# Placement of the per-step K and V scratch loads in the interleaved attention and projection schedule

A Trainium2 kernel in Tile, reviewed for correctness before it was run.

## The reference

~~~python
import numpy as np
import jax
import jax.numpy as jnp
def _softmax(x, axis=-1):
    return jax.nn.softmax(x, axis=axis)
def _gelu(x):
    return jax.nn.gelu(x, approximate=True)
def _silu(x):
    return jax.nn.silu(x)
def _sigmoid(x):
    return jax.nn.sigmoid(x)
def _layernorm(x, axis=-1, eps=1e-05):
    m = jnp.mean(x, axis=axis, keepdims=True)
    v = jnp.var(x, axis=axis, keepdims=True)
    return (x - m) / jnp.sqrt(v + eps)
def _scatter_add(tgt, idx, src, axis=0):
    return tgt.at[idx].add(src)
def _segment_sum(src, seg, n):
    return jax.ops.segment_sum(src, seg, n)
kernel_name = 'mk_xattn_seq_d2_seqx_r2_f949a3'
def setup_inputs(seed: int=0):
    np.random.seed(seed)
    _w = jnp.asarray
    def _rec_inputs():
        import jax
        import jax.numpy as jnp
        _rk = jax.random.key(seed)
        x = -0.0001108 + 0.9999 * jax.random.normal(jax.random.fold_in(_rk, 1), (8, 100, 640), jnp.float32)
        _lenS = 100 - jax.random.randint(jax.random.fold_in(_rk, 7), (8,), 0, max(1, 100 // 4) + 1, jnp.int32)
        _lenS2 = 722 - jax.random.randint(jax.random.fold_in(_rk, 8), (8,), 0, max(1, 722 // 4) + 1, jnp.int32)
        _ctx_2048P = jax.random.normal(jax.random.fold_in(_rk, 11), (8, 16, 1024), jnp.float32)
        _ctx_2048c = jax.random.dirichlet(jax.random.fold_in(_rk, 511), 0.3 * jnp.ones((16,), jnp.float32), (8, 722))
        _ctx_2048t = jnp.einsum('bsk,bkd->bsd', _ctx_2048c, _ctx_2048P)
        _ctx_2048t = _ctx_2048t * jax.lax.rsqrt(jnp.mean(jnp.square(_ctx_2048t)) + 1e-12) * 0.953939
        ctx_2048 = -0.000395056 + 1.00006 * (_ctx_2048t + 0.3 * jax.random.normal(jax.random.fold_in(_rk, 611), (8, 722, 1024), jnp.float32))
        fside_S_0 = jax.random.uniform(jax.random.fold_in(_rk, 12), (100,), jnp.float32, 0.0, 0.999707)
        return (x, ctx_2048, fside_S_0)
    x, ctx_2048, fside_S_0 = _rec_inputs()
    def _L0_xattn_setup():
        import jax, jax.numpy as jnp
        import numpy as np
        NUM_HEADS = 20
        TEXT_LEN = 77
        IP_SCALE = 1.0
        def _attend(q, k, v, sm_scale):
            scores = jnp.einsum('bhsd,bhld->bhsl', q, k) * sm_scale
            probs = jax.nn.softmax(scores, axis=-1)
            return jnp.einsum('bhsl,bhld->bhsd', probs, v)
        def _split_heads(x, h):
            b, s, c = x.shape
            return x.reshape(b, s, h, c // h).transpose(0, 2, 1, 3)
        def _merge_heads(x):
            b, h, s, d = x.shape
            return x.transpose(0, 2, 1, 3).reshape(b, s, h * d)
        key = jax.random.key(seed)
        ks = jax.random.split(key, 8)
        B, S, C, CC, L = (8, 2048, 640, 1024, TEXT_LEN + 4)
        sd_q = 1.0 / np.sqrt(C)
        sd_kv = 1.0 / np.sqrt(CC)
        return {'hidden_states': jax.random.normal(ks[0], (B, S, C), jnp.float32), 'encoder_hidden_states': jax.random.normal(ks[1], (B, L, CC), jnp.float32), 'Wq': jax.random.normal(ks[2], (C, C), jnp.float32) * sd_q, 'Wk': jax.random.normal(ks[3], (C, CC), jnp.float32) * sd_kv, 'Wv': jax.random.normal(ks[4], (C, CC), jnp.float32) * sd_kv, 'Wk_ip': jax.random.normal(ks[5], (C, CC), jnp.float32) * sd_kv, 'Wv_ip': jax.random.normal(ks[6], (C, CC), jnp.float32) * sd_kv, 'Wo': jax.random.normal(ks[7], (C, C), jnp.float32) * sd_q, 'bo': jnp.zeros((C,), jnp.float32)}
    _L0_xattn_all = _L0_xattn_setup()
    _L0_xattn_in = {k: v for k, v in _L0_xattn_all.items() if k in ('Wq', 'Wk', 'Wv', 'Wk_ip', 'Wv_ip', 'Wo', 'bo')}
    del _L0_xattn_all
    def _L1_xattn_setup():
        import jax, jax.numpy as jnp
        import numpy as np
        import math
        HEADS = 20
        NUM_TOKENS = 4
        SEM_SCALE = 0.5
        IP_SCALE = 1.0
        TEXT_LEN = 77
        def _split_heads(x, B, H, D):
            return x.reshape(B, -1, H, D).transpose(0, 2, 1, 3)
        key = jax.random.key(seed)
        ks = jax.random.split(key, 10)
        B, S, C, CD = (4, 2048, 640, 1024)
        def g(k, shape, std=1.0):
            return jax.random.normal(k, shape, dtype=jnp.float32) * std
        return {'hidden_states': g(ks[0], (B, S, C)), 'encoder_hidden_states': g(ks[1], (B, TEXT_LEN + NUM_TOKENS, CD)), 'spatial_mask': jax.random.uniform(ks[2], (S,), dtype=jnp.float32), 'Wq': g(ks[3], (C, C), 1.0 / math.sqrt(C)), 'Wk': g(ks[4], (CD, C), 1.0 / math.sqrt(CD)), 'Wv': g(ks[5], (CD, C), 1.0 / math.sqrt(CD)), 'Wk_ip': g(ks[6], (CD, C), 1.0 / math.sqrt(CD)), 'Wv_ip': g(ks[7], (CD, C), 1.0 / math.sqrt(CD)), 'Wout': g(ks[8], (C, C), 1.0 / math.sqrt(C)), 'bout': jnp.zeros((C,), dtype=jnp.float32)}
    _L1_xattn_all = _L1_xattn_setup()
    _L1_xattn_in = {k: v for k, v in _L1_xattn_all.items() if k in ('Wq', 'Wk', 'Wv', 'Wk_ip', 'Wv_ip', 'Wout', 'bout')}
    del _L1_xattn_all
    return {'x': x, 'ctx_2048': ctx_2048, 'fside_S_0': fside_S_0, 'L0_xattn_Wq': _L0_xattn_in['Wq'], 'L0_xattn_Wk': _L0_xattn_in['Wk'], 'L0_xattn_Wv': _L0_xattn_in['Wv'], 'L0_xattn_Wk_ip': _L0_xattn_in['Wk_ip'], 'L0_xattn_Wv_ip': _L0_xattn_in['Wv_ip'], 'L0_xattn_Wo': _L0_xattn_in['Wo'], 'L0_xattn_bo': _L0_xattn_in['bo'], 'L1_xattn_Wq': _L1_xattn_in['Wq'], 'L1_xattn_Wk': _L1_xattn_in['Wk'], 'L1_xattn_Wv': _L1_xattn_in['Wv'], 'L1_xattn_Wk_ip': _L1_xattn_in['Wk_ip'], 'L1_xattn_Wv_ip': _L1_xattn_in['Wv_ip'], 'L1_xattn_Wout': _L1_xattn_in['Wout'], 'L1_xattn_bout': _L1_xattn_in['bout']}
def reference(x, ctx_2048, fside_S_0, L0_xattn_Wq, L0_xattn_Wk, L0_xattn_Wv, L0_xattn_Wk_ip, L0_xattn_Wv_ip, L0_xattn_Wo, L0_xattn_bo, L1_xattn_Wq, L1_xattn_Wk, L1_xattn_Wv, L1_xattn_Wk_ip, L1_xattn_Wv_ip, L1_xattn_Wout, L1_xattn_bout):
    import jax
    import jax.numpy as jnp
    def _L0_xattn_ref(hidden_states, encoder_hidden_states, Wq, Wk, Wv, Wk_ip, Wv_ip, Wo, bo):
        import jax, jax.numpy as jnp
        import numpy as np
        NUM_HEADS = 20
        TEXT_LEN = 77
        IP_SCALE = 1.0
        def _attend(q, k, v, sm_scale):
            scores = jnp.einsum('bhsd,bhld->bhsl', q, k) * sm_scale
            probs = jax.nn.softmax(scores, axis=-1)
            return jnp.einsum('bhsl,bhld->bhsd', probs, v)
        def _split_heads(x, h):
            b, s, c = x.shape
            return x.reshape(b, s, h, c // h).transpose(0, 2, 1, 3)
        def _merge_heads(x):
            b, h, s, d = x.shape
            return x.transpose(0, 2, 1, 3).reshape(b, s, h * d)
        residual = hidden_states
        B, S, C = hidden_states.shape
        H = NUM_HEADS
        D = C // H
        sm_scale = 1.0 / jnp.sqrt(jnp.asarray(D, hidden_states.dtype))
        text = encoder_hidden_states[:, :TEXT_LEN, :]
        ip = encoder_hidden_states[:, TEXT_LEN:, :]
        q = _split_heads(hidden_states @ Wq.T, H)
        k = _split_heads(text @ Wk.T, H)
        v = _split_heads(text @ Wv.T, H)
        out_text = _merge_heads(_attend(q, k, v, sm_scale))
        k_ip = _split_heads(ip @ Wk_ip.T, H)
        v_ip = _split_heads(ip @ Wv_ip.T, H)
        out_ip = _merge_heads(_attend(q, k_ip, v_ip, sm_scale))
        out = out_text + IP_SCALE * out_ip
        out = out @ Wo.T + bo
        return out + residual
    def _L1_xattn_ref(hidden_states, encoder_hidden_states, spatial_mask, Wq, Wk, Wv, Wk_ip, Wv_ip, Wout, bout):
        import jax, jax.numpy as jnp
        import numpy as np
        import math
        HEADS = 20
        NUM_TOKENS = 4
        SEM_SCALE = 0.5
        IP_SCALE = 1.0
        TEXT_LEN = 77
        def _split_heads(x, B, H, D):
            return x.reshape(B, -1, H, D).transpose(0, 2, 1, 3)
        B, S, C = hidden_states.shape
        D = C // HEADS
        scale = 1.0 / math.sqrt(D)
        residual = hidden_states
        text = encoder_hidden_states[:, :TEXT_LEN]
        ip = encoder_hidden_states[:, TEXT_LEN:]
        q = hidden_states @ Wq
        k_text = text @ Wk
        v_text = text @ Wv
        q_h = _split_heads(q, B, HEADS, D)
        k_h = _split_heads(k_text, B, HEADS, D)
        v_h = _split_heads(v_text, B, HEADS, D)
        logits = jnp.einsum('bhqd,bhkd->bhqk', q_h, k_h) * scale
        probs = jax.nn.softmax(logits, axis=-1)
        text_out = jnp.einsum('bhqk,bhkd->bhqd', probs, v_h)
        text_out = text_out.transpose(0, 2, 1, 3).reshape(B, S, C)
        ip_k = ip @ Wk_ip
        ip_v = ip @ Wv_ip
        ip_k_h = _split_heads(ip_k, B, HEADS, D)
        ip_v_h = _split_heads(ip_v, B, HEADS, D)
        scores = jnp.einsum('bhqd,bhkd->bhqk', q_h, ip_k_h) * scale
        text_probs = jax.nn.softmax(jnp.einsum('bqc,bkc->bqk', q, k_text) * scale, axis=-1)
        q_sem = jnp.einsum('bqk,bkc->bqc', text_probs, text)
        sem = jnp.einsum('bqc,bnc->bqn', q_sem, ip) * scale
        sem = jax.lax.stop_gradient(sem)
        fused = scores + SEM_SCALE * sem[:, None, :, :]
        ip_probs = jax.nn.softmax(fused, axis=-1)
        ip_probs = ip_probs * spatial_mask[None, None, :, None]
        ip_out = jnp.einsum('bhqk,bhkd->bhqd', ip_probs, ip_v_h)
        ip_out = ip_out.transpose(0, 2, 1, 3).reshape(B, S, C)
        hs = text_out + IP_SCALE * ip_out
        out = hs @ Wout + bout
        out = out + residual
        return out
    x = _L0_xattn_ref(x, ctx_2048, L0_xattn_Wq, L0_xattn_Wk, L0_xattn_Wv, L0_xattn_Wk_ip, L0_xattn_Wv_ip, L0_xattn_Wo, L0_xattn_bo)
    x = _L1_xattn_ref(x, ctx_2048, fside_S_0, L1_xattn_Wq, L1_xattn_Wk, L1_xattn_Wv, L1_xattn_Wk_ip, L1_xattn_Wv_ip, L1_xattn_Wout, L1_xattn_bout)
    return x
_drawn_inputs = setup_inputs
def setup_inputs(seed=0):
    import zlib
    import numpy as np
    out = dict(_drawn_inputs(seed))
    spreads = {'L0_xattn_bo': (0.0, 0.1), 'L1_xattn_bout': (0.0, 0.1)}
    factors = {}
    for name, (base, spread) in spreads.items():
        noise = np.random.default_rng([zlib.crc32(name.encode()), seed]).standard_normal(out[name].shape)
        drawn = base * np.exp(spread * noise) if base else spread * noise
        out[name] = jnp.asarray(drawn.astype(out[name].dtype))
    for name, factor in factors.items():
        out[name] = (out[name] * factor).astype(out[name].dtype)
    return out
~~~

## The kernel before

This version produced NaN or inf:

~~~text
NonfiniteError: k_d2_94 has 17024 nan elements, 20.62015503875969%
~~~

~~~python
import math
from contextlib import ExitStack
import concourse.bass as bass
import concourse.tile as tile
from concourse import mybir
from concourse.masks import make_identity
from concourse._compat import with_exitstack
F32 = mybir.dt.float32
AF = mybir.ActivationFunctionType
ALU = mybir.AluOpType
AX = mybir.AxisListType
P = 128
B = 8
S = 100
C = 640
CC = 1024
NT = 77
NI = 645
NL = NI - 5 * P
NK = NI + NT
KA = 512
KB = NK - KA
H = 20
D = C // H
NC_ = C // P
NCC = CC // P
NTAIL = NL + NT
SCALE = 1.0 / math.sqrt(D)
SEM_SCALE = 0.5
NU = 2 * B
HC = C // 2
HK = NCC // 2
NB = 5
BLOCKS = [(j * P, (j + 1) * P if j < NB - 1 else NI) for j in range(NB)]
NX = NI - (NB - 1) * P
BIG = [(0, 256), (256, 512), (512, NI)]
PAIRS = [(2 * i, 2 * i + 1) for i in range(NU // 2 - 1)]
GROUPS = [list(p) for p in PAIRS] + [[NU - 2], [NU - 1]]
@with_exitstack
def two_layer_xattn(
    ctx: ExitStack,
    tc: tile.TileContext,
    x_t: bass.AP,
    ip_t: bass.AP,
    text_t: bass.AP,
    left_t: bass.AP,
    text_n: bass.AP,
    mask: bass.AP,
    bias: bass.AP,
    wq: list,
    wkt: list,
    wvt: list,
    wki: list,
    wvi: list,
    wo: list,
    out: bass.AP,
):
    nc = tc.nc
    PSUM = bass.MemoryType.PSUM
    const = ctx.enter_context(tc.tile_pool(name="const", bufs=1))
    wpool = ctx.enter_context(tc.tile_pool(name="w", bufs=1))
    cpool = ctx.enter_context(tc.tile_pool(name="ctx", bufs=2))
    dram = ctx.enter_context(tc.tile_pool(name="scratch", bufs=1, space=bass.MemoryType.DRAM))
    kt_d = [[dram.tile([P, B * NT], F32, tag=f"kt{l}_{c}", name=f"kt_d{l}_{c}") for c in range(NC_)] for l in range(2)]
    vt_d = [dram.tile([B * NT, C], F32, tag=f"vt{l}", name=f"vt_d{l}") for l in range(2)]
    vl_d = [dram.tile([B * NL, C], F32, tag=f"vl{l}", name=f"vl_d{l}") for l in range(2)]
    x1_d = [dram.tile([P, 2, NC_, S], F32, tag=f"x1_{g}", name=f"x1_d{g}") for g in range(B // 2)]
    q_d = [
        [dram.tile([P, 2, NC_, S], F32, tag=f"q{l}_{g}", name=f"q_d{l}_{g}") for g in range(B // 2)] for l in range(2)
    ]
    k_d = [dram.tile([P, NC_, NI], F32, tag=f"k_{u}", name=f"k_d{u}") for u in range(NU)]
    v_d = [dram.tile([NB * P, C], F32, tag=f"v_{u}", name=f"v_d{u}") for u in range(NU)]
    g_d = [dram.tile([NT, NI], F32, tag=f"g_{b}", name=f"g_d{b}") for b in range(B)]
    ident = const.tile([P, P], F32, tag="ident", name="ident")
    make_identity(nc, ident)
    bias_sb = const.tile([P, 2, NC_], F32, tag="bias", name="bias_sb")
    mask_sb = const.tile([S, 2], F32, tag="mask", name="mask_sb")
    nc.vector.memset(mask_sb[:, 0:1], 1.0)
    def load_rows(pool, src, n, tag, name, bufs):
        tiles = []
        for k in range(n):
            t = pool.tile([P, C], F32, tag=tag, name=f"{name}_{k}", bufs=bufs)
            nc.sync.dma_start(t, src[k * P : (k + 1) * P, :])
            tiles.append(t)
        return tiles
    evac_turn = [0]
    def evac(dst, src):
        evac_turn[0] ^= 1
        if evac_turn[0]:
            nc.scalar.copy(dst, src)
        else:
            nc.vector.tensor_copy(dst, src)
    W = {}
    def load_quarters(kind, src, n):
        rows = src.rearrange("(k p) n -> p k n", p=P)
        for i in range(2):
            for j in range(2):
                load_quarter(kind, rows, n, i, j)
    def load_quarter(kind, rows, n, i, j):
        t = wpool.tile([P, HK, n], F32, tag=f"w{kind}{i}{j}", name=f"w{kind}{i}{j}")
        nc.sync.dma_start(t, rows[:, HK * i : HK * (i + 1), n * j : n * (j + 1)])
        W[kind, f"b{i + 1}{j + 1}"] = t
    def weight_sums(kind, n):
        b11, b12, b21, b22 = (W[kind, f"b{x}"] for x in ("11", "12", "21", "22"))
        t2, t3, t4 = (wpool.tile([P, HK, n], F32, tag=f"w{kind}t{x}", name=f"w{kind}t{x}") for x in (2, 3, 4))
        nc.vector.tensor_tensor(t3, b22, b12, ALU.subtract)
        nc.vector.tensor_tensor(b12, b12, b11, ALU.subtract)
        nc.vector.tensor_tensor(t2, b22, b12, ALU.subtract)
        nc.vector.tensor_tensor(t4, b21, t2, ALU.subtract)
        W[kind, "t1"], W[kind, "t2"], W[kind, "t3"], W[kind, "t4"] = b12, t2, t3, t4
    def load_wv(l):
        load_quarters("v", wvi[l], HC)
        weight_sums("v", HC)
    def load_wk(l):
        load_quarters("k", wki[l], 2 * P)
        weight_sums("k", 2 * P)
        W["k", 4] = wpool.tile([P, NCC, P], F32, tag="wk4", name=f"wk4_{l}")
        nc.sync.dma_start(W["k", 4], wki[l].rearrange("(k p) n -> p k n", p=P)[:, :, 4 * P :])
    def load_x(us, n0, n1):
        n = n1 - n0
        if len(us) == 2:
            t = cpool.tile([P, 2, NCC, NX], F32, tag="x", name=f"x_{us[0]}_{n0}")
            for i, u in enumerate(us):
                nc.sync.dma_start(t[:, i, :, :n], ip_t[u % B].rearrange("k p n -> p k n")[:, :, n0:n1])
        else:
            t = cpool.tile([P, NCC, 2 * NX], F32, tag="x", name=f"x_{us[0]}_{n0}")
            nc.sync.dma_start(t[:, :, :n], ip_t[us[0] % B].rearrange("k p n -> p k n")[:, :, n0:n1])
        return t
    with ExitStack() as es:
        fp = es.enter_context(tc.tile_pool(name="first", bufs=1))
        ps_f = es.enter_context(tc.tile_pool(name="ps_first", bufs=3, space=PSUM))
        xt = fp.tile([P, B, NC_, S], F32, tag="x", name="xt")
        wq0 = []
        nc.sync.dma_start(xt, x_t)
        for k in range(NC_):
            wq0 += load_rows(fp, wq[0][k * P : (k + 1) * P, :], 1, "wq", f"wq0_{k}", NC_)
        text_sb, wkt0 = [], []
        for k in range(NCC):
            t = fp.tile([P, B * NT], F32, tag="text", name=f"text_{k}", bufs=NCC)
            nc.sync.dma_start(t, text_t[k])
            text_sb.append(t)
            wkt0 += load_rows(fp, wkt[0][k * P : (k + 1) * P, :], 1, "wt", f"wkt0_{k}", 12)
        left_sb = fp.tile([P, NCC, B * NL], F32, tag="left", name="left_sb")
        nc.sync.dma_start(left_sb, left_t)
        nc.sync.dma_start(bias_sb, bias.rearrange("l p c -> p l c"))
        nc.sync.dma_start(mask_sb[:, 1:2], mask)
        for c in range(NC_):
            ps = ps_f.tile([P, 1024], F32, tag="f", name=f"psq_{c}")
            for g in range(2):
                for k in range(NC_):
                    nc.tensor.matmul(
                        ps[:, g * 512 : g * 512 + 4 * S],
                        lhsT=wq0[k][:, c * P : (c + 1) * P],
                        rhs=xt[:, 4 * g : 4 * g + 4, k, :],
                        start=(k == 0),
                        stop=(k == NC_ - 1),
                    )
            t = fp.tile([P, B * S], F32, tag="q", name=f"q0_{c}", bufs=2)
            nc.scalar.activation(
                t.rearrange("p (g n) -> p g n", g=2),
                ps.rearrange("p (g n) -> p g n", g=2)[:, :, : 4 * S],
                AF.Copy,
                scale=SCALE,
            )
            for g in range(B // 2):
                nc.gpsimd.dma_start(
                    q_d[0][g][:, :, c, :], t[:, 2 * g * S : 2 * (g + 1) * S].rearrange("p (b s) -> p b s", s=S)
                )
        def text_k(l, w):
            half = B * NT // 2
            for c in range(NC_):
                ps = ps_f.tile([P, 1024], F32, tag="f", name=f"pskt_{l}_{c}")
                for g in range(2):
                    for k in range(NCC):
                        nc.tensor.matmul(
                            ps[:, g * 512 : g * 512 + half],
                            lhsT=w[k][:, c * P : (c + 1) * P],
                            rhs=text_sb[k][:, g * half : (g + 1) * half],
                            start=(k == 0),
                            stop=(k == NCC - 1),
                        )
                t = fp.tile([P, C], F32, tag="ev", name=f"kt_{l}_{c}", bufs=3)
                evac(
                    t[:, : 2 * half].rearrange("p (g n) -> p g n", g=2),
                    ps.rearrange("p (g n) -> p g n", g=2)[:, :, :half],
                )
                nc.gpsimd.dma_start(kt_d[l][c], t[:, : 2 * half])
        def rows_by_weights(lhs, w, m, name, dst):
            ps = ps_f.tile([P, 1024], F32, tag="f", name=f"ps{name}")
            for g in range(2):
                for k in range(NCC):
                    nc.tensor.matmul(
                        ps[:m, g * 512 : g * 512 + 320],
                        lhsT=lhs[k],
                        rhs=w[k][:, g * 320 : (g + 1) * 320],
                        start=(k == 0),
                        stop=(k == NCC - 1),
                    )
            t = fp.tile([P, C], F32, tag="ev", name=name, bufs=3)
            evac(
                t[:m].rearrange("p (g n) -> p g n", g=2),
                ps.rearrange("p (g n) -> p g n", g=2)[:m, :, :320],
            )
            nc.gpsimd.dma_start(dst, t[:m])
        def text_v(l, w):
            for r in range(0, B * NT, P):
                m = min(P, B * NT - r)
                rows_by_weights([t[:, r : r + m] for t in text_sb], w, m, f"vt_{l}_{r}", vt_d[l][r : r + m, :])
        def left_v(l, w):
            rows_by_weights([left_sb[:, k, :] for k in range(NCC)], w, B * NL, f"vl_{l}", vl_d[l])
        def wt(src, name):
            return load_rows(fp, src, NCC, "wt", name, 12)
        with tc.manual_schedule(engines={mybir.EngineType.PE}):
            wvt0 = wt(wvt[0], "wvt0")
            text_k(0, wkt0)
            text_v(0, wvt0)
            wkt1 = wt(wkt[1], "wkt1")
            text_k(1, wkt1)
            wvt1 = wt(wvt[1], "wvt1")
            text_v(1, wvt1)
            left_v(0, wt(wvi[0], "wl0"))
            left_v(1, wt(wvi[1], "wl1"))
            load_wv(0)
            load_wk(0)
    ps_sc = ctx.enter_context(tc.tile_pool(name="ps_sc", bufs=1, space=PSUM))
    ps_pt = ctx.enter_context(tc.tile_pool(name="ps_pt", bufs=2, space=PSUM))
    ps_pj = ctx.enter_context(tc.tile_pool(name="ps_pj", bufs=2, space=PSUM))
    spool = ctx.enter_context(tc.tile_pool(name="sums", bufs=1))
    opool = ctx.enter_context(tc.tile_pool(name="made", bufs=2))
    kpool = ctx.enter_context(tc.tile_pool(name="k", bufs=2))
    vpool = ctx.enter_context(tc.tile_pool(name="v", bufs=2))
    tpool = ctx.enter_context(tc.tile_pool(name="tail", bufs=2))
    ppool = ctx.enter_context(tc.tile_pool(name="p", bufs=2))
    stat = ctx.enter_context(tc.tile_pool(name="stat", bufs=3))
    one = ctx.enter_context(tc.tile_pool(name="one", bufs=1))
    ks, vs, qs_, vts, sems, texts, kt5 = {}, {}, {}, {}, {}, {}, {}
    group_of = {u: (g, us.index(u)) for g, us in enumerate(GROUPS) for u in us}
    hsg, resg = {}, {}
    def load_q(u):
        l, b = divmod(u, B)
        t = tpool.tile([P, NC_, S], F32, tag="q", name=f"q_{u}")
        nc.sync.dma_start(t, q_d[l][b // 2][:, b % 2])
        qs_[u] = t
    def load_vt(u):
        l, b = divmod(u, B)
        t = tpool.tile([NTAIL, C], F32, tag="vt", name=f"vt_{u}")
        nc.sync.dma_start(t[:NL], vl_d[l][b * NL : (b + 1) * NL, :])
        nc.sync.dma_start(t[NL:], vt_d[l][b * NT : (b + 1) * NT, :])
        vts[u] = t
    def load_kv(u, c):
        l, b = divmod(u, B)
        t = kpool.tile([P, NK], F32, tag="k", name=f"k_{u}_{c}")
        nc.sync.dma_start(t[:, :NI], k_d[u][:, c, :])
        nc.sync.dma_start(t[:, NI:], kt_d[l][c][:, b * NT : (b + 1) * NT])
        ks[u, c] = t
        t = vpool.tile([P, NB, P], F32, tag="v", name=f"v_{u}_{c}")
        nc.sync.dma_start(t, v_d[u].rearrange("(j p) n -> p j n", p=P)[:, :, c * P : (c + 1) * P])
        vs[u, c] = t
    def load_sem(u):
        b = u % B
        t = one.tile([P, NC_, NT], F32, tag="kt5", name=f"kt5_{u}")
        for c in range(NC_):
            nc.sync.dma_start(t[:, c, :], kt_d[1][c][:, b * NT : (b + 1) * NT])
        kt5[u] = t
        t = one.tile([NT, NI], F32, tag="g", name=f"g_{u}")
        nc.sync.dma_start(t, g_d[b])
        texts[u] = t
    def load_res(g):
        us = GROUPS[g]
        l, b = divmod(us[0], B)
        t = one.tile([P, 2, NC_, S], F32, tag="res", name=f"res_{g}")
        n = len(us)
        if l == 0:
            nc.sync.dma_start(t[:, :n], x_t[:, b : b + n])
        else:
            nc.sync.dma_start(t[:, :n], x1_d[b // 2][:, b % 2 : b % 2 + n])
        resg[g] = t
    def product_ps(name):
        return ps_pj.tile([P, 512], F32, tag="pj", name=name)
    def seven(name, product, area):
        c11, c12, c21, c22 = area
        ps = {}
        n = c11.free_size()
        def flat(which):
            a = ps[which][:, :n]
            return a if len(c11.shape) == 2 else a.rearrange("p (r n) -> p r n", r=c11.shape[1])
        def first():
            ps["a"] = product_ps(f"{name}_a")
            product(ps["a"], 1, False)
            nc.scalar.copy(c11, flat("a"))
        def sixth():
            ps["b"] = product_ps(f"{name}_b")
            product(ps["b"], 6, False)
            nc.vector.tensor_tensor(c12, flat("b"), c11, ALU.add)
        def second():
            product(ps["a"], 2, True)
            nc.scalar.copy(c11, flat("a"))
        def seventh():
            ps["c"] = product_ps(f"{name}_c")
            product(ps["c"], 7, False)
            nc.vector.tensor_tensor(c21, flat("c"), c12, ALU.add)
        def fifth():
            ps["d"] = product_ps(f"{name}_d")
            product(ps["d"], 5, False)
            nc.vector.tensor_tensor(c22, flat("d"), c21, ALU.add)
        def fourth():
            ps["e"] = product_ps(f"{name}_e")
            product(ps["e"], 4, False)
            nc.vector.tensor_tensor(c21, flat("e"), c21, ALU.add)
        def third():
            product(ps["d"], 3, True)
            nc.vector.tensor_tensor(c12, flat("d"), c12, ALU.add)
        return [first, sixth, second, seventh, fifth, fourth, third]
    WHICH = {1: "b11", 2: "b21", 3: "b22", 4: "t4", 5: "t1", 6: "t2", 7: "t3"}
    def pair_tasks(us):
        l = us[0] // B
        tasks, xs = [], {}
        if l:
            text = {}
            def load_text():
                text[0] = one.tile([P, NCC, 2 * NT], F32, tag="textt", name=f"textt_{us[0]}")
                b = us[0] % B
                nc.sync.dma_start(text[0], text_t.rearrange("k p n -> p k n")[:, :, b * NT : (b + 2) * NT])
            tasks.append((0.0, load_text))
        for j, (n0, n1) in enumerate(BLOCKS):
            n = n1 - n0
            sums, vo, ko = {}, {}, {}
            def begin(j=j, n=n, sums=sums, vo=vo, ko=ko):
                if j == 0:
                    xs[0] = load_x(us, *BLOCKS[0])
                if j + 1 < NB:
                    xs[j + 1] = load_x(us, *BLOCKS[j + 1])
                x = xs[j][:, :, :, :n]
                t = spool.tile([P, 4, HK, NX], F32, tag="s", name=f"s_{us[0]}_{j}")
                a11, a12, a21, a22 = (x[:, i, HK * h : HK * (h + 1)] for i in range(2) for h in range(2))
                s1, s2, s3, s4 = (t[:, i, :, :n] for i in range(4))
                nc.vector.tensor_tensor(s1, a21, a22, ALU.add)
                nc.vector.tensor_tensor(s2, s1, a11, ALU.subtract)
                nc.vector.tensor_tensor(s3, a11, a21, ALU.subtract)
                nc.vector.tensor_tensor(s4, a12, s2, ALU.subtract)
                sums.update({1: a11, 2: a12, 3: s4, 4: a22, 5: s1, 6: s2, 7: s3})
                vo[0] = opool.tile([P, 2, C], F32, tag="vo", name=f"vo_{us[0]}_{j}")
                ko[0] = opool.tile([P, 2, NC_, NX], F32, tag="ko", name=f"ko_{us[0]}_{j}")
            def last_k(j=j, n=n, ko=ko):
                ps = product_ps(f"psk4_{us[0]}_{j}")
                for k in range(NCC):
                    nc.tensor.matmul(
                        ps[:, : 2 * n], lhsT=W["k", 4][:, k, :], rhs=xs[j][:, :, k, :n],
                        start=(k == 0), stop=(k == NCC - 1),
                    )
                nc.scalar.copy(ko[0][:, :, 4, :n], ps[:, : 2 * n].rearrange("p (i n) -> p i n", i=2))
            def text_by_image(i, j=j, n0=n0, n=n):
                ps = ps_pt.tile([P, 512], F32, tag="pt", name=f"psg_{us[i]}_{j}")
                for k in range(NCC):
                    nc.tensor.matmul(
                        ps[:NT, :n], lhsT=text[0][:, k, i * NT : (i + 1) * NT], rhs=xs[j][:, i, k, :n],
                        start=(k == 0), stop=(k == NCC - 1),
                    )
                t = one.tile([NT, NX], F32, tag="gst", name=f"gst_{us[i]}_{j}", bufs=2)
                nc.scalar.copy(t[:, :n], ps[:NT, :n])
                nc.sync.dma_start(g_d[us[i] % B][:, n0 : n0 + n], t[:, :n])
            def v_product(ps, which, go_on, sums=sums):
                for k in range(HK):
                    nc.tensor.matmul(
                        ps[:, :HC], lhsT=sums[which][:, k, :P], rhs=W["v", WHICH[which]][:, k, :],
                        start=(k == 0 and not go_on), stop=(k == HK - 1), skip_group_check=True,
                    )
            def k_product(ps, which, go_on, sums=sums, n=n):
                for r in range(2):
                    for k in range(HK):
                        nc.tensor.matmul(
                            ps[:, r * n : (r + 1) * n],
                            lhsT=W["k", WHICH[which]][:, k, r * P : (r + 1) * P], rhs=sums[which][:, k, :],
                            start=(r == 0 and k == 0 and not go_on), stop=(k == HK - 1), skip_group_check=True,
                        )
            def v_step(i, j=j, vo=vo, made={}, v_product=v_product):
                if i == 0:
                    o = vo[0]
                    made[j] = seven(
                        f"psv_{us[0]}_{j}", v_product, (o[:, 0, :HC], o[:, 0, HC:], o[:, 1, :HC], o[:, 1, HC:])
                    )
                made[j][i]()
                if i == 6:
                    for h, u in enumerate(us):
                        nc.sync.dma_start(v_d[u][j * P : (j + 1) * P, :], vo[0][:, h])
            def k_step(i, j=j, n0=n0, n=n, ko=ko, made={}, k_product=k_product):
                if i == 0:
                    o = ko[0]
                    made[j] = seven(
                        f"psk_{us[0]}_{j}", k_product,
                        tuple(o[:, h, 2 * m : 2 * m + 2, :n] for h in range(2) for m in range(2)),
                    )
                made[j][i]()
                if i == 6:
                    for h, u in enumerate(us):
                        nc.sync.dma_start(k_d[u][:, :, n0 : n0 + n], ko[0][:, h, :, :n])
            tasks.append((0.0, begin))
            tasks.append((3.6, last_k))
            if l:
                tasks += [(1.8, lambda i=i, f=text_by_image: f(i)) for i in range(2)]
            tasks += [(2.15, lambda i=i, f=v_step: f(i)) for i in range(7)]
            tasks += [(1.8, lambda i=i, f=k_step: f(i)) for i in range(7)]
        return tasks
    def single_tasks(u, cs, halves, with_text=False):
        tasks, xs, text = [], {}, {}
        def quarter(kind, k, h):
            return W[kind, f"b{k // HK + 1}{h + 1}"][:, k % HK]
        for m, (n0, n1) in enumerate(BIG):
            n = n1 - n0
            def begin(m=m):
                if m == 0:
                    xs[0] = load_x((u,), *BIG[0])
                    if with_text:
                        b = u % B
                        text[0] = one.tile([P, NCC, 2 * NT], F32, tag="textt", name=f"textt_{u}")
                        nc.sync.dma_start(
                            text[0][:, :, :NT], text_t.rearrange("k p n -> p k n")[:, :, b * NT : (b + 1) * NT]
                        )
                if m + 1 < len(BIG):
                    xs[m + 1] = load_x((u,), *BIG[m + 1])
            def k_one(c, m=m, n0=n0, n=n):
                ps = product_ps(f"psk1_{u}_{c}_{m}")
                for k in range(NCC):
                    w = W["k", 4][:, k] if c == 4 else quarter("k", k, c // 2)[:, c % 2 * P : (c % 2 + 1) * P]
                    nc.tensor.matmul(
                        ps[:, :n], lhsT=w, rhs=xs[m][:, k, :n], start=(k == 0), stop=(k == NCC - 1)
                    )
                t = opool.tile([P, 256], F32, tag="ko", name=f"ko1_{u}_{c}_{m}")
                nc.scalar.copy(t[:, :n], ps[:, :n])
                nc.sync.dma_start(k_d[u][:, c, n0 : n0 + n], t[:, :n])
            def v_one(j, h, m=m, n0=n0):
                ps = product_ps(f"psv1_{u}_{j}_{h}")
                at = j * P - n0
                for k in range(NCC):
                    nc.tensor.matmul(
                        ps[:, :HC], lhsT=xs[m][:, k, at : at + P], rhs=quarter("v", k, h),
                        start=(k == 0), stop=(k == NCC - 1),
                    )
                t = opool.tile([P, HC], F32, tag="vo", name=f"vo1_{u}_{j}_{h}")
                nc.scalar.copy(t, ps[:, :HC])
                nc.sync.dma_start(v_d[u][j * P : (j + 1) * P, h * HC : (h + 1) * HC], t)
            def text_one(m=m, n0=n0, n=n):
                ps = ps_pt.tile([P, 512], F32, tag="pt", name=f"psg_{u}_{m}")
                for k in range(NCC):
                    nc.tensor.matmul(
                        ps[:NT, :n], lhsT=text[0][:, k, :NT], rhs=xs[m][:, k, :n],
                        start=(k == 0), stop=(k == NCC - 1),
                    )
                t = one.tile([NT, 2 * NX], F32, tag="gst", name=f"gst_{u}_{m}", bufs=2)
                nc.scalar.copy(t[:, :n], ps[:NT, :n])
                nc.sync.dma_start(g_d[u % B][:, n0 : n0 + n], t[:, :n])
            tasks.append((0.0, begin))
            tasks += [(0.0137 * n, lambda c=c, f=k_one: f(c)) for c in cs]
            tasks += [(4.3, lambda j=j, h=h, f=v_one: f(j, h)) for j in range(n0 // P, n1 // P) for h in halves]
            if with_text:
                tasks.append((0.0137 * n, text_one))
        return tasks
    sem_state = {}
    def sem_logits(u):
        ps = ps_pt.tile([P, 512], F32, tag="pt", name=f"psm1_{u}")
        for c in range(NC_):
            nc.tensor.matmul(
                ps[:S, :NT], lhsT=qs_[u][:, c, :], rhs=kt5[u][:, c, :], start=(c == 0), stop=(c == NC_ - 1)
            )
        st = stat.tile([S, 3], F32, tag="sst", name=f"sst_{u}", bufs=2)
        tp = one.tile([S, NT], F32, tag="tp", name=f"tp_{u}")
        nc.vector.tensor_reduce(st[:, 0:1], ps[:S, :NT], AX.X, ALU.max, negate=True)
        nc.scalar.activation(tp, ps[:S, :NT], AF.Exp, bias=st[:, 0:1], accum_out=st[:, 1:2])
        nc.vector.reciprocal(st[:, 2:3], st[:, 1:2])
        nc.vector.tensor_scalar(tp, tp, st[:, 2:3], None, ALU.mult)
        sem_state[u] = tp
    def sem_transpose(u):
        ps = ps_pt.tile([P, 512], F32, tag="pt", name=f"psm2_{u}")
        nc.tensor.transpose(ps[:NT, :S], sem_state[u], ident[:S, :S])
        tpt = one.tile([NT, S], F32, tag="tpt", name=f"tpt_{u}")
        nc.scalar.copy(tpt, ps[:NT, :S])
        sem_state[u] = tpt
    def sem_scores(u, g):
        if g == 0:
            sems[u] = tpool.tile([S, NI], F32, tag="sem", name=f"sem_{u}")
        n0, n1 = ((0, 323), (323, NI))[g]
        ps = ps_pt.tile([P, 512], F32, tag="pt", name=f"psm4_{u}_{g}")
        nc.tensor.matmul(ps[:S, : n1 - n0], lhsT=sem_state[u], rhs=texts[u][:, n0:n1], start=True, stop=True)
        nc.scalar.activation(sems[u][:, n0:n1], ps[:S, : n1 - n0], AF.Copy, scale=SEM_SCALE * SCALE)
    wos, qst = {}, {}
    def load_wo(kind, src, g):
        for c in range(NC_):
            t = wpool.tile([P, NC_, P], F32, tag="wo", name=f"{kind}_{g}_{c}", bufs=2)
            nc.sync.dma_start(t, src.rearrange("(k p) n -> p k n", p=P)[:, :, c * P : (c + 1) * P])
            wos[kind, g, c] = t
    def out_piece(g, c):
        us = GROUPS[g]
        l, n = us[0] // B, len(us)
        res, cols = resg[g], len(us) * S
        ps = ps_pt.tile([P, 512], F32, tag="pt", name=f"pso_{g}_{c}")
        for k in range(NC_):
            nc.tensor.matmul(
                ps[:, :cols], lhsT=wos["o", g, c][:, k, :], rhs=hsg[g][:, :n, k, :],
                start=(k == 0), stop=(k == NC_ - 1),
            )
        r = res[:, :n, c, :]
        nc.vector.scalar_tensor_tensor(
            r, ps[:, :cols].rearrange("p (b s) -> p b s", s=S), bias_sb[:, l, c : c + 1], r, ALU.add, ALU.add
        )
        if l:
            b = us[0] % B
            nc.gpsimd.dma_start(out.rearrange("b p c s -> p b c s")[:, b : b + n, c, :], r)
        elif c == NC_ - 1:
            nc.gpsimd.dma_start(x1_d[g], res)
    def q_piece(g, c):
        if c == 0:
            qst[g] = one.tile([P, 2, NC_, S], F32, tag="qst", name=f"qst_{g}")
        ps = ps_pt.tile([P, 512], F32, tag="pt", name=f"psq1_{g}_{c}")
        for k in range(NC_):
            nc.tensor.matmul(
                ps[:, : 2 * S], lhsT=wos["q", g, c][:, k, :], rhs=resg[g][:, :, k, :],
                start=(k == 0), stop=(k == NC_ - 1),
            )
        nc.scalar.activation(
            qst[g][:, :, c, :], ps[:, : 2 * S].rearrange("p (b s) -> p b s", s=S), AF.Copy, scale=SCALE
        )
        if c == NC_ - 1:
            nc.gpsimd.dma_start(q_d[1][g], qst[g])
    pr, stats, sct = {}, {}, {}
    def scores(u, c, part):
        k0, k1 = ((0, KA), (KA, NK))[part]
        if part == 0:
            pr[u, c] = ppool.tile([S, 4, NK], F32, tag="p", name=f"p_{u}_{c}")
            stats[u, c] = stat.tile([S, 14, 4], F32, tag="st", name=f"st_{u}_{c}")
        sc = ps_sc.tile([P, 4, 512], F32, tag="sc", name=f"sc_{u}_{c}_{part}")
        for i in range(4):
            rows = slice(32 * i, 32 * i + 32)
            nc.tensor.matmul(
                sc[:S, i, : k1 - k0], lhsT=qs_[u][rows, c, :], rhs=ks[u, c][rows, k0:k1], start=True, stop=True
            )
        p, st, l = pr[u, c], stats[u, c], u // B
        n = min(k1, NI) - k0
        if l == 0:
            nc.vector.tensor_reduce(st[:, part, :], sc[:S, :, :n], AX.X, ALU.max, negate=True)
        for i in range(4):
            if l == 0:
                img, sign = sc[:S, i, :n], 1.0
            else:
                img, sign = p[:, i, k0 : k0 + n], -1.0
                nc.vector.tensor_tensor_reduce(
                    out=img, in0=sc[:S, i, :n], in1=sems[u][:, k0 : k0 + n], scale=-1.0, scalar=3.0e38,
                    op0=ALU.add, op1=ALU.min, accum_out=st[:, part, i : i + 1],
                )
            nc.scalar.activation(
                p[:, i, k0 : k0 + n], img, AF.Exp, bias=st[:, part, i : i + 1], scale=sign,
                accum_out=st[:, 3 + part, i : i + 1],
            )
        if part == 0:
            return
        nc.vector.tensor_reduce(st[:, 2, :], sc[:S, :, n:KB], AX.X, ALU.max, negate=True)
        for i in range(4):
            nc.scalar.activation(
                p[:, i, NI:], sc[:S, i, n:KB], AF.Exp, bias=st[:, 2, i : i + 1], accum_out=st[:, 5, i : i + 1]
            )
        lo, f, rz, mul = st[:, 6, :], st[:, 7:9, :], st[:, 9:11, :], st[:, 11:13, :]
        nc.vector.tensor_tensor(lo, st[:, 0, :], st[:, 1, :], ALU.min)
        nc.vector.tensor_tensor(f, lo.unsqueeze(1).to_broadcast([S, 2, 4]), st[:, 0:2, :], ALU.subtract)
        nc.scalar.activation(f, f, AF.Exp)
        nc.vector.tensor_tensor(st[:, 3:5, :], st[:, 3:5, :], f, ALU.mult)
        nc.vector.tensor_tensor(st[:, 4, :], st[:, 3, :], st[:, 4, :], ALU.add)
        nc.vector.reciprocal(rz, st[:, 4:6, :])
        nc.vector.scalar_tensor_tensor(
            mul, f, mask_sb[:, l : l + 1], rz[:, 0:1, :].to_broadcast([S, 2, 4]), ALU.mult, ALU.mult
        )
        for i in range(4):
            nc.gpsimd.tensor_scalar(p[:, i, :KA], p[:, i, :KA], mul[:, 0, i : i + 1], None, ALU.mult)
        nc.vector.tensor_tensor(
            p[:, :, KA:NI], p[:, :, KA:NI], mul[:, 1, :].unsqueeze(2).to_broadcast([S, 4, NI - KA]), ALU.mult
        )
        nc.vector.tensor_tensor(
            p[:, :, NI:], p[:, :, NI:], rz[:, 1, :].unsqueeze(2).to_broadcast([S, 4, NT]), ALU.mult
        )
    pts = {}
    def transposes(u, c, j):
        if j == 0:
            pts[u, c] = one.tile([P, 6, 4 * S], F32, tag="pt", name=f"pt_{u}_{c}")
        rows = P if j < 5 else NTAIL
        ps = ps_pt.tile([P, 512], F32, tag="pt", name=f"pspt_{u}_{c}_{j}")
        for i in range(4):
            nc.tensor.transpose(
                ps[:rows, i * S : (i + 1) * S], pr[u, c][:, i, j * P : j * P + rows], ident[:S, :S]
            )
        dst, src = pts[u, c][:rows, j, :], ps[:rows, : 4 * S]
        if j % 3 == 2:
            nc.scalar.copy(dst, src)
        else:
            nc.vector.tensor_copy(dst, src)
    def values(u, c):
        g, at = group_of[u]
        if c == 0 and at == 0:
            hsg[g] = one.tile([P, 2, NC_, S], F32, tag="hs", name=f"hs_{g}")
        pt = pts[u, c]
        ps = ps_pt.tile([P, 512], F32, tag="pt", name=f"pv_{u}_{c}")
        for j in range(6):
            for i in range(4):
                if j < 5:
                    lhs = vs[u, c][:, j, i * D : (i + 1) * D]
                else:
                    lhs = vts[u][:, (4 * c + i) * D : (4 * c + i + 1) * D]
                rows = P if j < 5 else NTAIL
                nc.tensor.matmul(
                    ps[32 * i : 32 * i + 32, :S], lhsT=lhs, rhs=pt[:rows, j, i * S : (i + 1) * S],
                    start=(j == 0), stop=(j == 5),
                )
        nc.vector.tensor_copy(hsg[g][:, at, c, :], ps[:, :S])
    def production():
        plan = []
        for i in range(1, len(PAIRS)):
            tasks = pair_tasks(PAIRS[i])
            if i == B // 2 - 1:
                at = max(n for n, (t, _) in enumerate(tasks) if t == 2.15) + 1
                tasks = tasks[:at] + [(0.0, lambda: load_wv(1))] + tasks[at:] + [(0.0, lambda: load_wk(1))]
            plan.append((10 * (i - 1), 10 * i - 0.5, tasks))
        def plain_weights():
            for kind, src, n in (("v", wvi[1], HC), ("k", wki[1], 2 * P)):
                load_quarter(kind, src.rearrange("(k p) n -> p k n", p=P), n, 0, 1)
        u, n = NU - 2, 5 * (NU - 4)
        plan.append((n, n + 9.5, [(0.0, plain_weights)] + single_tasks(u, (0, 1, 2), (0, 1), True)))
        n += 10
        plan.append((n, n + 1.5, single_tasks(u, (3, 4), ())))
        plan.append((n + 1.5, n + 4.5, single_tasks(u + 1, (0,), (0,), True)))
        n += 5
        plan.append((n - 0.5, n + 0.5, single_tasks(u + 1, (1,), ())))
        plan.append((n + 0.5, n + 1.5, single_tasks(u + 1, (2,), ())))
        plan.append((n + 1.5, n + 2.5, single_tasks(u + 1, (3,), (1,))))
        plan.append((n + 2.5, n + 3.5, single_tasks(u + 1, (4,), ())))
        timed = []
        for a, b, tasks in plan:
            total, done = sum(t for t, _ in tasks), 0.0
            for t, f in tasks:
                timed.append((a + (b - a) * done / total, f))
                done += t
        return timed
    def small_work(u, p):
        at = [[] for _ in range(4)]
        if p == 4 and NU > u + 1 >= B:
            w = u + 1
            at[0].append(lambda: sem_logits(w))
            at[1].append(lambda: sem_transpose(w))
            at[2] += [lambda g=g: sem_scores(w, g) for g in range(2)]
        g = next((g for g, us in enumerate(GROUPS) if us[-1] == u - 1), None)
        if g is not None and p == 1:
            for i, c in enumerate(range(NC_)):
                at[min(i, 3)].append(lambda c=c: out_piece(g, c))
        if g is not None and g < B // 2 and p == 2:
            for i, c in enumerate(range(NC_)):
                at[min(i, 3)].append(lambda c=c: q_piece(g, c))
        return at
    def loads(u, p):
        g = next((g for g, us in enumerate(GROUPS) if us[-1] == u - 1), None)
        nu, np_ = (u, p + 1) if p < 4 else (u + 1, 0)
        if nu < NU:
            load_kv(nu, np_)
        if p == 0:
            for i, us in enumerate(GROUPS):
                if us[-1] == u:
                    load_res(i)
            if g is not None:
                load_wo("o", wo[GROUPS[g][0] // B], g)
        if p == 1 and g is not None and g < B // 2:
            load_wo("q", wq[1], g)
        if p == 3 and u + 1 < NU:
            load_vt(u + 1)
            load_q(u + 1)
            if u + 1 >= B:
                load_sem(u + 1)
    def run(fs):
        for f in fs:
            f()
    with tc.manual_schedule(engines={mybir.EngineType.PE}):
        for _, f in pair_tasks(PAIRS[0]):
            f()
        load_q(0)
        load_vt(0)
        load_kv(0, 0)
        todo = production()
        done = [0]
        def make(until):
            while done[0] < len(todo) and todo[done[0]][0] < until:
                todo[done[0]][1]()
                done[0] += 1
        last = None
        for u in range(NU):
            for p in range(NC_):
                n = NC_ * u + p
                at = small_work(u, p)
                loads(u, p)
                scores(u, p, 0)
                make(n + 0.25)
                run(at[0])
                if last:
                    transposes(*last, 0)
                    transposes(*last, 1)
                make(n + 0.5)
                run(at[1])
                if last:
                    transposes(*last, 2)
                    transposes(*last, 3)
                scores(u, p, 1)
                make(n + 0.75)
                run(at[2])
                if last:
                    transposes(*last, 4)
                    transposes(*last, 5)
                make(n + 1)
                run(at[3])
                if last:
                    values(*last)
                last = (u, p)
        load_wo("o", wo[1], len(GROUPS) - 1)
        for j in range(6):
            transposes(*last, j)
        values(*last)
        for c in range(NC_):
            out_piece(len(GROUPS) - 1, c)
def kernel(
    x, ctx_2048, fside_S_0,
    L0_xattn_Wq, L0_xattn_Wk, L0_xattn_Wv, L0_xattn_Wk_ip, L0_xattn_Wv_ip, L0_xattn_Wo, L0_xattn_bo,
    L1_xattn_Wq, L1_xattn_Wk, L1_xattn_Wv, L1_xattn_Wk_ip, L1_xattn_Wv_ip, L1_xattn_Wout, L1_xattn_bout,
):
    import numpy as np
    import concourse.bacc as bacc
    from concourse.bass_utils import run_bass_kernel_spmd
    cx = np.asarray(ctx_2048)
    nc = bacc.Bacc("TRN2", target_bir_lowering=False, num_devices=1)
    arrays = {}
    def given(name, a):
        a = np.ascontiguousarray(a)
        arrays[name] = a
        return nc.dram_tensor(name, a.shape, mybir.dt.from_np(a.dtype), kind="ExternalInput").ap()
    x_t = given("x_t", np.asarray(x).reshape(B, S, NC_, P).transpose(3, 0, 2, 1))
    ip_t = given("ip_t", cx[:, NT:].transpose(0, 2, 1).reshape(B, NCC, P, NI))
    text_t = given("text_t", cx[:, :NT].transpose(2, 0, 1).reshape(NCC, P, B * NT))
    left_t = given("left_t", cx[:, NT + 5 * P :].transpose(2, 0, 1).reshape(NCC, P, B * NL).transpose(1, 0, 2))
    text_n = given("text_n", cx[:, :NT])
    mask = given("mask", np.asarray(fside_S_0).reshape(S, 1))
    bias = given(
        "bias", np.stack([np.asarray(L0_xattn_bo), np.asarray(L1_xattn_bout)]).reshape(2, NC_, P).transpose(0, 2, 1)
    )
    w = []
    for name, first, second in (
        ("wq", L0_xattn_Wq, L1_xattn_Wq),
        ("wkt", L0_xattn_Wk, L1_xattn_Wk),
        ("wvt", L0_xattn_Wv, L1_xattn_Wv),
        ("wki", L0_xattn_Wk_ip, L1_xattn_Wk_ip),
        ("wvi", L0_xattn_Wv_ip, L1_xattn_Wv_ip),
        ("wo", L0_xattn_Wo, L1_xattn_Wout),
    ):
        w.append([given(f"{name}0", np.asarray(first).T), given(f"{name}1", np.asarray(second))])
    out = nc.dram_tensor("out_0", (B, P, NC_, S), F32, kind="ExternalOutput").ap()
    with tile.TileContext(nc) as tc:
        two_layer_xattn(tc, x_t, ip_t, text_t, left_t, text_n, mask, bias, *w, out)
    r = run_bass_kernel_spmd(nc, [arrays], core_ids=[0])
    got = r.results[0]["out_0"]
    return np.ascontiguousarray(got.transpose(0, 3, 2, 1).reshape(B, S, C))
~~~

## The change

The kernel interleaves the attention of one unit with the tasks that project keys and values for later units and park them in DRAM scratch. The change splits the combined load into `load_k` and `load_v` and moves both behind `make(n + 0.75)`. K for the next step and V for the current step are thus fetched only after the producing tasks of that step have been issued. K still arrives one step ahead of its scores, and V arrives before `values`, which runs one step later.

~~~diff
--- before.py
+++ after.py
@@ -246,14 +246,15 @@
         t = tpool.tile([NTAIL, C], F32, tag="vt", name=f"vt_{u}")
         nc.sync.dma_start(t[:NL], vl_d[l][b * NL : (b + 1) * NL, :])
         nc.sync.dma_start(t[NL:], vt_d[l][b * NT : (b + 1) * NT, :])
         vts[u] = t
-    def load_kv(u, c):
+    def load_k(u, c):
         l, b = divmod(u, B)
         t = kpool.tile([P, NK], F32, tag="k", name=f"k_{u}_{c}")
         nc.sync.dma_start(t[:, :NI], k_d[u][:, c, :])
         nc.sync.dma_start(t[:, NI:], kt_d[l][c][:, b * NT : (b + 1) * NT])
         ks[u, c] = t
+    def load_v(u, c):
         t = vpool.tile([P, NB, P], F32, tag="v", name=f"v_{u}_{c}")
         nc.sync.dma_start(t, v_d[u].rearrange("(j p) n -> p j n", p=P)[:, :, c * P : (c + 1) * P])
         vs[u, c] = t
     def load_sem(u):
@@ -652,11 +653,8 @@
                 at[min(i, 3)].append(lambda c=c: q_piece(g, c))
         return at
     def loads(u, p):
         g = next((g for g, us in enumerate(GROUPS) if us[-1] == u - 1), None)
-        nu, np_ = (u, p + 1) if p < 4 else (u + 1, 0)
-        if nu < NU:
-            load_kv(nu, np_)
         if p == 0:
             for i, us in enumerate(GROUPS):
                 if us[-1] == u:
                     load_res(i)
@@ -676,9 +674,9 @@
         for _, f in pair_tasks(PAIRS[0]):
             f()
         load_q(0)
         load_vt(0)
-        load_kv(0, 0)
+        load_k(0, 0)
         todo = production()
         done = [0]
         def make(until):
             while done[0] < len(todo) and todo[done[0]][0] < until:
@@ -702,8 +700,12 @@
                     transposes(*last, 2)
                     transposes(*last, 3)
                 scores(u, p, 1)
                 make(n + 0.75)
+                load_v(u, p)
+                nu, np_ = (u, p + 1) if p < 4 else (u + 1, 0)
+                if nu < NU:
+                    load_k(nu, np_)
                 run(at[2])
                 if last:
                     transposes(*last, 4)
                     transposes(*last, 5)
~~~

## The check

The check is the build for the chip, then a run in the instruction-level simulator with its race detector on. The run must end, and the outputs must be finite and agree with the reference within bounds. The ways it can end:

A. it passes
B. a data race: two accesses to the same memory (SBUF, PSUM or DRAM) that nothing orders, a PSUM bank conflict among them
C. a semaphore race: a wait that different increments can meet, or an increment or clear that is not ordered with a wait and can change what the wait sees
D. deadlock or hang: instructions wait on each other for ever, whether the build finds the cycle, the simulator stops, or the run times out
E. NaN or inf turns up in an output or on the way
F. wrong values: finite, but they differ from the reference by more than the check allows
G. a read of memory that was never written or still holds another tile's data, or an access out of bounds
H. the build refuses the kernel: no space, an operand or instruction that the hardware rules do not allow, or a check of the builder such as low-precision accumulation
I. the chip stops the program with an error

## The review, before the run

**What the old failure was.** 17024 = 128 × 133 elements of a [128, 645] read, which is the last block (`NX` = 133) of `k_d[2]`. At n = 9 the load was traced before the tasks timed between 9 and 9.5. Tile orders a DRAM read only after writes traced earlier. A write traced later waits for the read instead. So every scratch load must follow all its writers in code order.

**K loads after the change.** Pair i occupies (10(i-1), 10i-0.5). `load_k(2i, 0)` is traced at n = 10i-1 after `make(n + 0.75)`, so every task is issued.
- Unit 14: c = 0..2 finish before 69.5 and are first read at 69.75. c = 3, 4 finish before 71.5 and are first read at 72.75.
- Unit 15: the windows end at 74.5, 75.5, 76.5, 77.5 and 78.5. The loads come at 74.75 through 78.75. Safe.

**V loads.** `load_v(15, 2)` is the first to need columns from 320 up (half 1). Those are issued in (76.5, 77.5) and the load comes after `make(77.75)`. Units up to 14 have V complete before they start. Safe.

**Slots.** `kpool` has two slots. The next K replaces one whose last matmul was in the previous step. `vpool` has two slots, and V of step n-2 was consumed by `values(*last)` at the end of step n-1. No cycle with the fixed PE order.

**Other prefetches, still at the head of the step in `loads`.**
- `load_q`: `q_d[1][g]` is written at u = 2g+2, p = 2, long before the units among 8 to 15 that read it. Safe.
- `load_res`: `x1_d` is written at u = 2g+2 and read from u = 9. Tag `res` has one slot. `res_7` waits for `out_piece(6)`, and nothing earlier on PE needs it. Safe.
- `load_vt` reads scratch finished in the first phase. Safe.
- `load_sem(u + 1)` at p = 3 reads all 645 columns: `nc.sync.dma_start(t, g_d[b])`. Its writers are production tasks, so it needs the same count.

**`load_sem` for pairs.** One block costs 34.85, five cost 174.25, over 9.5 steps. In pair 4, block 4 begins at 37.6 and its two `text_by_image` tasks fall at 37.80 and 37.89. `load_sem(8)` is traced at the head of n = 38, after `make(38)`. It fits by a tenth of a step. Pairs 5 and 6 repeat this.

**`load_sem` for unit 14.** It is traced at u = 13, p = 3, so n = 68, with only tasks timed below 68 issued. The producer is `single_tasks(u, (0, 1, 2), (0, 1), True)` over (60, 69.5).
- Costs for m = 0 and m = 1: 3 × 3.51 + 4 × 4.3 + 3.51 = 31.2 each.
- Cost for m = 2: 3 × 1.82 + 2 × 4.3 + 1.82 = 15.9. The total is 78.35.
- `text_one` for m = 2 is the last task, at 60 + 9.5 × 76.5 / 78.35 = 69.3.

That is after 68, so `g_d[6][:, 512:645]` has no earlier writer. Batch 6 is written by nobody else, since units 8 to 13 write batches 0 to 5. The read therefore takes 77 × 133 = 10241 unwritten elements, again 20.6 %. The late write is then ordered behind the read, so timing cannot rescue it.

**`load_sem` for unit 15.** Traced at n = 73. Its `text_one` tasks fall at about 72.4, 73.6 and 74.4, so columns 256 to 644 of `g_d[7]` are missing too.

The simulator fills unwritten memory with NaN, and the earlier scratch read was reported as nonfinite. The same report is expected here.

**Numerics and weights.** `plain_weights` restores `b12`, which `weight_sums` overwrote, after pair 6 ends. The `sem` scaling uses SCALE once in q and once in `SEM_SCALE * SCALE`, as the reference does. The negated `tensor_tensor_reduce` with `scale=sign` gives exp(s - max) if the scale applies to the sum. PSUM use is unchanged.

Least trusted place: `load_sem(u + 1)` inside `loads`, for the two single units.

A 4 %, B 1 %, C 1 %, D 2 %, E 87 %, F 2 %, G 2 %, H 1 %, I 0 %.

Forecast: E

## The result

The version produced NaN or inf.

~~~text
NonfiniteError: g_d6_130 has 10241 nan elements, 20.62015503875969%
~~~

## The repair

A later version passed the same check. Against the failing version:

~~~diff
--- before.py
+++ after.py
@@ -263,8 +263,9 @@
         for c in range(NC_):
             nc.sync.dma_start(t[:, c, :], kt_d[1][c][:, b * NT : (b + 1) * NT])
         kt5[u] = t
+    def load_g(u):
         t = one.tile([NT, NI], F32, tag="g", name=f"g_{u}")
-        nc.sync.dma_start(t, g_d[b])
+        nc.sync.dma_start(t, g_d[u % B])
         texts[u] = t
     def load_res(g):
         us = GROUPS[g]
@@ -616,12 +617,12 @@
             if i == B // 2 - 1:
                 at = max(n for n, (t, _) in enumerate(tasks) if t == 2.15) + 1
                 tasks = tasks[:at] + [(0.0, lambda: load_wv(1))] + tasks[at:] + [(0.0, lambda: load_wk(1))]
-            plan.append((10 * (i - 1), 10 * i - 0.5, tasks))
+            plan.append((10 * (i - 1), 10 * i - 0.6, tasks))
         def plain_weights():
             for kind, src, n in (("v", wvi[1], HC), ("k", wki[1], 2 * P)):
                 load_quarter(kind, src.rearrange("(k p) n -> p k n", p=P), n, 0, 1)
         u, n = NU - 2, 5 * (NU - 4)
-        plan.append((n, n + 9.5, [(0.0, plain_weights)] + single_tasks(u, (0, 1, 2), (0, 1), True)))
+        plan.append((n, n + 9.4, [(0.0, plain_weights)] + single_tasks(u, (0, 1, 2), (0, 1), True)))
         n += 10
         plan.append((n, n + 1.5, single_tasks(u, (3, 4), ())))
         plan.append((n + 1.5, n + 4.5, single_tasks(u + 1, (0,), (0,), True)))
@@ -643,7 +644,7 @@
             w = u + 1
             at[0].append(lambda: sem_logits(w))
             at[1].append(lambda: sem_transpose(w))
-            at[2] += [lambda g=g: sem_scores(w, g) for g in range(2)]
+            at[3] += [lambda g=g: sem_scores(w, g) for g in range(2)]
         g = next((g for g, us in enumerate(GROUPS) if us[-1] == u - 1), None)
         if g is not None and p == 1:
             for i, c in enumerate(range(NC_)):
@@ -695,6 +696,8 @@
                     transposes(*last, 0)
                     transposes(*last, 1)
                 make(n + 0.5)
+                if p == 4 and NU > u + 1 >= B:
+                    load_g(u + 1)
                 run(at[1])
                 if last:
                     transposes(*last, 2)
~~~

## Which parts matter

Each of these was run through the same check:

- only the part of the repair at lines 619 to 619 (from `plan.append((10 * (i - 1), 10 * i - 0.5, tasks))`) of the failing version: produced NaN or inf, as before
- only the part of the repair at lines 624 to 624 (from `plan.append((n, n + 9.5, [(0.0, plain_weights)] + single_tasks(u, (0, `) of the failing version: produced NaN or inf, as before
- only the part of the repair at lines 646 to 646 (from `at[2] += [lambda g=g: sem_scores(w, g) for g in range(2)]`) of the failing version: produced NaN or inf, as before
- the repair without its part at lines 619 to 619 (from `plan.append((10 * (i - 1), 10 * i - 0.5, tasks))`) of the failing version: passed the check
- the repair without its part at lines 624 to 624 (from `plan.append((n, n + 9.5, [(0.0, plain_weights)] + single_tasks(u, (0, `) of the failing version: passed the check
- the repair without its part at lines 646 to 646 (from `at[2] += [lambda g=g: sem_scores(w, g) for g in range(2)]`) of the failing version: passed the check

## Why

**The fault.** `loads` calls `load_sem(u + 1)` when `p == 3`, at the head of the step. Inside it, `nc.sync.dma_start(t, g_d[b])` reads all 645 columns of a scratch tensor that production tasks fill piece by piece. The framework orders a read behind the writes traced before it. A write traced later is placed after the read. Every `text_one` task of a unit must therefore be issued before that unit's load of `g_d`.

**The arithmetic for unit 14.** Its load is traced at u = 13, p = 3, which is n = 68. By then the last `make` was `make(68)`. The producing tasks are spread over 60 to 69.5.
- The task costs are 31.23 for each of the two 256-column blocks and 15.89 for the 133-column block, 78.35 in all.
- The three `text_one` tasks get times 60 + 9.5 × 27.7 / 78.35 = 63.4, 60 + 9.5 × 58.9 / 78.35 = 67.1, and 60 + 9.5 × 76.5 / 78.35 = 69.3.
- The first two are below 68 and the third is not.

Columns 512 to 644 of `g_d[6]` are thus unwritten at the read. That is 77 × 133 = 10241 elements out of 77 × 645, or 20.62 %, which are the count and percentage in the message. The name `g_d6` matches batch 14 mod 8 = 6. Only unit 14 writes or reads that batch's scratch.

**What the change had already cured.** The earlier report, on `k_d2`, was the same fault in the K loads. Moving `load_k` and `load_v` behind `make(n + 0.75)` removed it. The `g_d` load was left at its old place, and the run then stopped there.

**Unit 15.** It had the same fault. Its load was traced at n = 73, while its last two `text_one` tasks have times of about 73.6 and 74.4. The run stopped before that could show (not run).

**What the repair does.** It splits out `load_g` and calls it at `p == 4` after `make(n + 0.5)`.
- For unit 14 that is after `make(69.5)`. With the window ending at `n + 9.4` the last `text_one` is at 60 + 9.4 × 76.5 / 78.35 = 69.18, and with the old window it is at 69.28. Both are below 69.5.
- For unit 15 it is after `make(74.5)`, and the last `text_one` is at 71.5 + 3 × 37.35 / 39.17 = 74.36.
- For the layer-1 pairs the last `text_by_image` is at about 37.8 in the first window (37.9 before the repair), far below 39.5.

The read now follows all its writes in code order, so the dependency is real. This cures the fault and does not merely silence the check. `sem_scores` still runs after `load_g`, because both `at[2]` and `at[3]` come later in the same step.

**What the part runs decide.** Three further edits are neither sufficient nor individually necessary: `10 * i - 0.6`, `n + 9.4` and the move of `sem_scores` from `at[2]` to `at[3]`. Each alone still gave NaN or inf, and the repair without any one of them passed. The first two widen the margin in the schedule. The third gives the load more steps of code before its use.

**What is not settled.** No run applied the `load_g` move alone, or removed the three other edits together. The counts above (69.28 < 69.5 and 74.36 < 74.5) say the move alone should pass (not run). The margins of 0.22 and 0.14 step are thin.

## On a chip

It would do harm there too: by the code, the read of `g_d[6]` is ordered ahead of its last write, so 133 columns of the semantic scores for unit 14 would come from whatever that DRAM held. What unwritten DRAM contains on a chip is not shown, so whether the output would be NaN or finite and wrong is open.

## The review in hindsight

The review named both the cause and the letter. The deciding step was to leave the moved loads and ask which other prefetches still sat at the head of the step: "Its writers are production tasks, so it needs the same count."

It then computed the time of the last task, 60 + 9.5 × 76.5 / 78.35 = 69.3, against the 68 reached by `make`. That gave 77 × 133 = 10241 elements at 20.6 %, the count and percentage of the tool's message. Reading the old report of 17024 elements as the 128 × 133 unwritten last block of a [128, 645] read supplied the mechanism. It also made NaN the likely report rather than an unwritten-memory refusal.

It also separated the pairs, where the load fits by about a tenth of a step, from the two single units, where it does not. No real flaw shows in the steps that the runs bear on.

## What to carry to other kernels

When a prefetch reads scratch that is filled piece by piece by tasks issued later in the program, its place in code order must follow the last task that writes the part it reads, because a write traced after the read cannot feed it. If one such load is moved to cure a NaN, list every other load of task-filled scratch and count each against the issue time of its last writer, above all for units with a different task list. A NaN count that factors into rows times the width of one block points to a block of that width as the missing one.
